# A change to a kernel

A Trainium2 kernel in Tile for eight cores. Each change is traced through the code before it is run; then its result is given, and at the end why.

## The inputs

From the reference program:

~~~python
kernel_name = 'mk_vit_tower_d1_tok_img768_r4_1944f4'
~~~

The reference program's inputs, by name, type and shape, before any split over the cores:

~~~text
x: bfloat16 [32, 3, 96, 96]
L0_tok_ln1_g: bfloat16 [768]
L0_tok_ln1_b: bfloat16 [768]
L0_tok_Wl: bfloat16 [768, 192]
L0_tok_bl: bfloat16 [192]
L0_tok_ln2_g: bfloat16 [192]
L0_tok_ln2_b: bfloat16 [192]
L0_attn_W_qkv: bfloat16 [192, 576]
L0_attn_b_qkv: bfloat16 [576]
L0_attn_W_out: bfloat16 [192, 192]
L0_attn_b_out: bfloat16 [192]
L0_ffn_w_router: bfloat16 [192, 8]
L0_ffn_wi: bfloat16 [8, 192, 768]
L0_ffn_wo: bfloat16 [8, 768, 192]
~~~

## The kernel

This version passes the check below.

~~~python
import ml_dtypes
import numpy as np
from concourse import mybir
from concourse.libnrt import PhysicalAddress, get_dma_mask_from_physical, logical_to_physical_core_id
BF = mybir.dt.bfloat16
F32 = mybir.dt.float32
ACT = mybir.ActivationFunctionType
ALU = mybir.AluOpType
AX = mybir.AxisListType
EPS = 1e-5
NEG = -30000.0
def input_shard_spec():
    return {"x": (("core_a", "core_b", "hbm"), None, None, None)}
class Consts:
    def __init__(self):
        self.cols, self.at, self.n = [], {}, 0
    def add(self, name, a):
        full = np.zeros((128, a.shape[1]), np.float32)
        full[: a.shape[0]] = a
        self.at[name] = (self.n, a.shape[0], a.shape[1])
        self.n += a.shape[1]
        self.cols.append(full)
    def array(self):
        return np.concatenate(self.cols, axis=1)
def make_consts():
    c = Consts()
    c.add("ident", np.eye(128))
    a = np.zeros((100, 36))
    pos = np.zeros((100, 72))
    for i in range(2):
        for q in range(36):
            a[64 * i + q, q + 1 :] = NEG
            pos[64 * i + q, 36 * i + q] = 1
    c.add("aneg", a)
    c.add("aneg3", np.concatenate([np.tile(a, (1, 3)), np.zeros((100, 20))], axis=1))
    c.add("pos", pos)
    sel = np.zeros((24, 8, 128))
    for g in range(8):
        for j in range(3):
            sel[3 * g + j, g, 36 * j : 36 * j + 36] = -1
    c.add("sel", sel.reshape(24, 1024))
    o = np.zeros((108, 2, 128))
    for p in range(108):
        j = p // 36
        for par in range(2):
            o[p, par, 48 * par + 16 * j : 48 * par + 16 * j + 16] = 1
    c.add("oblk", o.reshape(108, 256))
    c.add("tri", np.triu(np.ones((72, 72))))
    c.add("trs", np.triu(np.ones((72, 72)), 1))
    c.add("ones", np.ones((128, 96)))
    c.add("iota", np.tile(np.repeat(np.arange(1, 46), 8), (72, 1)))
    return c
def kernel(tc, ins, outs):
    nc = tc.nc
    out = outs[0]
    C = make_consts()
    cdram = nc.inline_tensor(C.array().astype(ml_dtypes.bfloat16), "cbf")
    km = np.zeros((128, 3), np.float32)
    for p in range(112):
        if p % 64 < 48:
            km[p, (p % 64) // 16] = 1
    fdram = nc.inline_tensor(np.concatenate([np.eye(128, dtype=np.float32), km], axis=1), "cf32")
    V, A, G, T, SP = nc.vector, nc.scalar, nc.gpsimd, nc.tensor, nc.sync
    with (
        tc.sbuf_pool(name="w", bufs=1) as wp,
        tc.psum_pool(name="ps", bufs=1) as pp,
    ):
        nbank = [0]
        def bank(i, shape, dt=F32):
            nbank[0] += 1
            return pp.tile(shape, dt, tag=f"b{i}", name=f"ps{nbank[0]}")
        def sb(shape, dt, name):
            return wp.tile(shape, dt, name=name)
        E = mybir.EngineType
        region = tc.manual_schedule(engines={E.PE, E.Activation, E.DVE, E.Pool})
        region.__enter__()
        xt = sb([112, 24, 96], BF, "xt")
        wg = sb([112, 8, 194], BF, "wg")
        fil = sb([128, 512], BF, "fil")
        selt = sb([16, 80], BF, "selt")
        V.memset(selt[:], 0.0)
        V.memset(fil[:].bitcast(F32), 0.0)
        V.memset(xt[32:64].bitcast(F32), 0.0)
        V.memset(wg[32:64].bitcast(F32), 0.0)
        def warm(b, n, cols=512):
            f = bank(b, [128, 512])
            for _ in range(n):
                T.matmul(f[:, 0:cols], fil[:, 0:128], fil[:, 0:cols], start=True, stop=True)
        x = ins["x"]
        Wl = ins["L0_tok_Wl"]
        wl = sb([48, 16, 192], BF, "wl")
        gb = sb([16, 2, 48], BF, "gb")
        wl_src = Wl[:, :].rearrange("(p k c) e -> c p k e", c=3, k=16)
        xv = x[:, :, :, :].rearrange("b c (hp p1) w -> c p1 b hp w", p1=16)
        def ldx(eng, c, b):
            eng.dma_start(out=xt[16 * c : 16 * c + 16, 6 * b : 6 * b + 6, :], in_=xv[c, :, b])
        def ldw(eng, c):
            eng.dma_start(out=wl[16 * c : 16 * c + 16], in_=wl_src[c])
        A.preload_act_table_set("natural_log_exp_and_others")
        G.dma_start(out=gb[:, 0], in_=ins["L0_tok_ln1_g"][:].rearrange("(p k) -> p k", p=16))
        G.affine_select(
            out=selt[:],
            in_=selt[:],
            compare_op=ALU.not_equal,
            fill=1.0,
            base=32,
            pattern=[[-1, 80]],
            channel_multiplier=1,
        )
        for c in range(3):
            ldw(SP, c)
        ldx(G, 0, 0)
        ldx(G, 1, 0)
        G.dma_start(out=gb[:, 1], in_=ins["L0_tok_ln1_b"][:].rearrange("(p k) -> p k", p=16))
        for c, b in ((2, 0), (2, 1), (0, 1), (2, 2), (0, 2), (0, 3), (2, 3)):
            ldx(SP, c, b)
        for c, b in ((1, 1), (1, 2), (1, 3)):
            ldx(G, c, b)
        bl = sb([1, 192], BF, "bl")
        g2 = sb([72, 192], BF, "g2")
        b2 = sb([72, 192], BF, "b2")
        G.dma_start(out=bl[:], in_=ins["L0_tok_bl"][:].rearrange("(o d) -> o d", o=1))
        cb = sb([128, C.n], BF, "cb")
        wr = sb([96, 2, 8], BF, "wr")
        cf = sb([128, 131], F32, "cf")
        wq = sb([97, 2, 576], BF, "wq")
        wo_ = sb([97, 2, 192], BF, "wout")
        SP.dma_start(out=wr[:], in_=ins["L0_ffn_w_router"][:, :].rearrange("(k p) c -> p k c", k=2))
        SP.dma_start(out=wo_[0:96], in_=ins["L0_attn_W_out"][:, :].rearrange("(k p) c -> p k c", k=2))
        SP.dma_start(out=cb[:], in_=cdram[:, :])
        SP.dma_start(out=wq[0:96], in_=ins["L0_attn_W_qkv"][:, :].rearrange("(k p) c -> p k c", k=2))
        SP.dma_start(out=cf[:], in_=fdram[:, :])
        G.dma_start(out=wo_[96:97, 1, :], in_=ins["L0_attn_b_out"][:].rearrange("(o d) -> o d", o=1))
        G.dma_start(out=g2[:], in_=ins["L0_tok_ln2_g"][:].partition_broadcast(72))
        G.dma_start(out=b2[:], in_=ins["L0_tok_ln2_b"][:].partition_broadcast(72))
        G.dma_start(out=wq[96:97, 1, :], in_=ins["L0_attn_b_qkv"][:].rearrange("(o d) -> o d", o=1))
        wi = sb([96, 8, 2, 768], BF, "wi")
        wo = sb([128, 8, 3, 2, 192], BF, "wo")
        for e in range(0, 8, 2):
            SP.dma_start(
                out=wi[:, e : e + 2].rearrange("p e k f -> p (e k) f"),
                in_=ins["L0_ffn_wi"][e : e + 2, :, :].rearrange("e (k p) f -> p (e k) f", k=2),
            )
        for e in range(0, 8, 2):
            SP.dma_start(
                out=wo[:, e : e + 2].rearrange("p e k s d -> p (e k) (s d)"),
                in_=ins["L0_ffn_wo"][e : e + 2, :, :].rearrange("e (k p s) d -> p (e k) (s d)", k=3, s=2),
            )
        def K(name):
            o, r, n = C.at[name]
            return cb[0:r, o : o + n]
        ident = K("ident")
        aneg, aneg3, pos = K("aneg"), K("aneg3"), K("pos")
        sel = K("sel").rearrange("p (g m) -> p g m", g=8)
        oblk = K("oblk").rearrange("p (a b) -> p a b", a=2)
        tri, trs = K("tri"), K("trs")
        o72 = K("ones")[0:72, 0:72]
        iota = K("iota").rearrange("p (c e) -> p c e", e=8)
        identf = cf[:, 0:128]
        kmask = cf[0:128, 128:131]
        eps = sb([128, 1], F32, "eps")
        V.memset(eps[:], EPS)
        on = sb([112, 96], BF, "on")
        V.memset(on[:], 1.0)
        V.memset(wg[0:48, :, 192:193], 1.0)
        V.memset(wg[64:112, :, 192:193], 1.0)
        xnT = sb([97, 2, 144], BF, "xnT")
        aT = sb([97, 2, 144], BF, "aT")
        xz = sb([97, 2, 3, 4, 128], BF, "xz")
        vblk = [sb([108, 2, 2, 2, 128], BF, f"vblk{pr}") for pr in range(2)]
        kb = [sb([128, 4, 128], BF, f"kb{hh}") for hh in range(2)]
        wqk = sb([97, 2, 2, 2, 128], BF, "wqk")
        wkm = sb([97, 2, 512], BF, "wkm")
        Gt = sb([72, 2, 8, 64], BF, "Gt")
        eo = sb([128, 4, 192], BF, "eo")
        ht = sb([128, 8, 6, 64], BF, "ht")
        every = sb([72, 7, 2, 192], BF, "every")
        def sm(name, shape, dt=F32):
            return wp.tile(shape, dt, name=name)
        def rstd_of(name, var_ap, shape):
            ln, r = sm(name + "l", shape), sm(name + "r", shape)
            A.activation(ln[:], var_ap, ACT.Ln, bias=eps[0:72])
            A.activation(r[:], ln[:], ACT.Exp, scale=-0.5)
            return r
        warm(7, 5)
        gp = bank(0, [48, 16])
        gq = bank(4, [48, 16])
        gbk = gb[:].rearrange("p g (k c) -> p g k c", c=3)
        def spread(dst, which):
            for c in range(3):
                T.matmul(dst[:], selt[:, 32 - 16 * c : 80 - 16 * c], gbk[:, which, :, c], start=(c == 0), stop=(c == 2))
        gs = sb([48, 16], F32, "gs")
        b1s = sb([48, 16], BF, "b1s")
        spread(gp, 0)
        V.tensor_copy(gs[:], gp[:])
        warm(7, 3)
        spread(gq, 1)
        for k in range(8):
            if k == 4:
                V.tensor_copy(b1s[:], gq[:])
            for s in range(2):
                o = wg[64 * s : 64 * s + 48, k, 0:192]
                i, g = wl[:, 8 * s + k], gs[:, 8 * s + k : 8 * s + k + 1]
                who = "VAVVAVVVAVVAVVAV"[2 * k + s]
                if who == "V":
                    V.tensor_scalar(o, i, g, None, ALU.mult)
                else:
                    A.activation(o, i, ACT.Copy, scale=g)
        Bp, cp_ = bank(1, [72, 192]), bank(3, [72, 192])
        for k in range(16):
            T.matmul(Bp[:], b1s[:, k : k + 1].to_broadcast([48, 72]), wl[:, k], start=(k == 0), stop=False)
        T.matmul(Bp[:], on[0:1, 0:72], bl[:], start=False, stop=True)
        for k in range(8):
            T.matmul(cp_[:], on[:, 0:72], wg[:, k, 0:192], start=(k == 0), stop=(k == 7))
        for hf in range(2):
            V.tensor_copy(xt[64:112, 12 * hf : 12 * hf + 12, 0:88], xt[0:48, 12 * hf : 12 * hf + 12, 8:96])
        xw = xt[:].rearrange("p r (w k) -> p (r w) k", k=16)
        y = [bank(i, [72, 193]) for i in (2, 6)]
        e2 = bank(0, [72, 2])
        Br, cs = sb([72, 192], F32, "Br"), sb([72, 192], F32, "cs")
        xsq, xs2 = [], []
        for t in range(2):
            xsq.append(sb([112, 72, 8], F32, f"xsq{t}"))
            xs2.append(sb([112, 72], BF, f"xs2{t}"))
            A.activation(xsq[t][:], xw[:, t::2, 0:8], ACT.Square)
        A.copy(cs[:], cp_[:])
        A.copy(Br[:], Bp[:])
        def y_of(t, ks):
            for k in ks:
                T.matmul(y[t][:], xw[:, t::2, k], wg[:, k, 0:193], start=(k == 0), stop=(k == 7))
        def e2_of(t):
            T.matmul(e2[:, t : t + 1], xs2[t][:], on[:, 0:1], start=True, stop=True)
        def red(t):
            with nc.allow_low_precision("partial sums of squares feed a bf16 matmul"):
                V.tensor_reduce(xs2[t][:], xsq[t][:], AX.X, ALU.add)
        def per_t(name, shape, dt=F32):
            return [sb(shape, dt, f"{name}{t}") for t in range(2)]
        nmu, msq, var = per_t("nmu", [72, 1]), per_t("msq", [72, 1]), per_t("var", [72, 1])
        z, yy, u, h, hc = (per_t(n, [72, 192]) for n in ("z", "yy", "u", "h", "hc"))
        lnt, r1, r2, r3w = per_t("lnt", [72, 3]), per_t("r1", [72, 1]), per_t("r2", [72, 1]), per_t("r3w", [72, 96])
        st2, st3 = per_t("st2", [72, 6]), per_t("st3", [72, 6])
        mv2, mv3 = per_t("mv2", [72, 2]), per_t("mv3", [72, 2])
        def nmu_of(t):
            V.tensor_scalar(nmu[t][:], y[t][:, 192:193], -1.0 / 768, None, ALU.mult)
        def msq_of(t):
            V.scalar_tensor_tensor(msq[t][:], y[t][:, 192:193], -1.0 / 768, nmu[t][:], ALU.mult, ALU.mult)
        def mom(t):
            nmu_of(t)
            msq_of(t)
        def var_of(t):
            V.scalar_tensor_tensor(var[t][:], e2[:, t : t + 1], 1.0 / 768, msq[t][:], ALU.mult, ALU.subtract)
            A.activation(lnt[t][:, 0:1], var[t][:], ACT.Ln, bias=eps[0:72])
            A.activation(r1[t][:], lnt[t][:, 0:1], ACT.Exp, scale=-0.5)
        def z_of(t):
            V.scalar_tensor_tensor(z[t][:], cs[:], nmu[t][:], y[t][:, 0:192], ALU.mult, ALU.add)
        def yy_of(t):
            V.scalar_tensor_tensor(yy[t][:], z[t][:], r1[t][:], Br[:], ALU.mult, ALU.add)
        def ln2(t):
            V.bn_stats(st2[t][:], yy[t][:])
        def ln2b(t):
            V.bn_aggr(mv2[t][:], st2[t][:])
            A.activation(lnt[t][:, 1:2], mv2[t][:, 1:2], ACT.Ln, bias=eps[0:72])
            A.activation(r2[t][:], lnt[t][:, 1:2], ACT.Exp, scale=-0.5)
        def u_of(t):
            V.scalar_tensor_tensor(u[t][:], yy[t][:], mv2[t][:, 0:1], g2[:], ALU.subtract, ALU.mult)
        def h_of(t):
            V.scalar_tensor_tensor(h[t][:], u[t][:], r2[t][:], b2[:], ALU.mult, ALU.add)
        def ln3(t):
            V.bn_stats(st3[t][:], h[t][:])
        def ln3b(t):
            V.bn_aggr(mv3[t][:], st3[t][:])
            A.activation(lnt[t][:, 2:3], mv3[t][:, 1:2], ACT.Ln, bias=eps[0:72])
            A.activation(r3w[t][:], lnt[t][:, 2:3].to_broadcast([72, 96]), ACT.Exp, scale=-0.5)
        def hc_of(t):
            V.tensor_scalar(hc[t][:], h[t][:], mv3[t][:, 0:1], None, ALU.subtract)
        wrs = bank(5, [96, 8])
        woT = bank(4, [96, 2, 2, 98], BF)
        wrc = sb([96, 2, 8], F32, "wrc")
        wrp = sb([96, 2, 2, 8], BF, "wrp")
        woTs = sb([96, 2, 2, 98], BF, "woTs")
        wrss = sb([96, 8], F32, "wrss")
        y_of(0, range(8))
        red(0)
        mom(0)
        z_of(0)
        y_of(1, range(4))
        e2_of(0)
        var_of(0)
        y_of(1, range(4, 8))
        red(1)
        for kc in range(2):
            T.matmul(wrs[:], on[0:96, :], wr[:, kc], start=(kc == 0), stop=(kc == 1))
        for dh in range(2):
            for kc in range(2):
                r = 96 + kc
                T.transpose(woT[:, dh, kc, 0:r], wo_[0:r, kc, 96 * dh : 96 * dh + 96], ident[0:r, 0:r])
        A.copy(wrss[:], wrs[:])
        e2_of(1)
        nmu_of(1)
        yy_of(0)
        msq_of(1)
        z_of(1)
        var_of(1)
        A.copy(woTs[:, :, 0, 0:96], woT[:, :, 0, 0:96])
        A.copy(woTs[:, :, 1, 0:97], woT[:, :, 1, 0:97])
        warm(7, 13)
        G.memset(xnT[96:97, 1, :], 1.0)
        G.memset(aT[96:97, 1, :], 1.0)
        for hh in range(2):
            G.memset(kb[hh][:].bitcast(F32), 0.0)
        G.tensor_scalar(wrss[:], wrss[:], 1.0 / 192, None, ALU.mult)
        G.tensor_tensor(
            out=wrc[:], in0=wr[:], in1=wrss[:].unsqueeze(1).to_broadcast([96, 2, 8]), op=ALU.subtract
        )
        G.tensor_copy(wrp[:, :, 0], wrc[:])
        G.tensor_tensor(out=wrp[:, :, 1], in0=wrc[:], in1=wrp[:, :, 0], op=ALU.subtract)
        for pr in range(2):
            G.memset(vblk[pr][:].bitcast(F32), 0.0)
        G.memset(xz[:].bitcast(F32), 0.0)
        for j in range(3):
            G.memset(xz[96:97, 1, j, :, 36 * j : 36 * j + 36], 1.0)
        G.memset(wqk[:].bitcast(F32), 0.0)
        G.memset(wkm[:].bitcast(F32), 0.0)
        for kc in range(2):
            r = 96 + kc
            src = wq[0:r, kc, 288:384].rearrange("p (a j c) -> p a j c", a=2, j=3)
            for a in range(2):
                dst = wkm[0:r, kc, 64 * a : 64 * a + 432].rearrange("p (j x) -> p j x", x=144)[:, :, 0:16]
                G.tensor_copy(dst, src[:, a])
            for qk in range(2):
                src = wq[0:r, kc, 192 * qk : 192 * qk + 192].rearrange("p (h a c) -> p h a c", h=2, a=2)
                dst = wqk[0:r, kc, qk].rearrange("p h (a c) -> p h a c", a=2)[:, :, :, 0:48]
                if qk == 0:
                    G.tensor_scalar(dst, src, 0.25, None, ALU.mult)
                else:
                    G.tensor_copy(dst, src)
        ln2(0)
        ln2b(0)
        u_of(0)
        yy_of(1)
        ln2(1)
        h_of(0)
        ln2b(1)
        ln3(0)
        u_of(1)
        ln3b(0)
        h_of(1)
        hc_of(0)
        ln3(1)
        wrf = sb([97, 2, 2, 8], F32, "wrf")
        wor = sb([97, 2, 2, 8], BF, "wor")
        S = [bank(1 + par, [100, 2, 2, 3, 36]) for par in range(2)]
        for par in range(2):
            T.matmul(
                S[par][:].rearrange("p h t j k -> p (h t j) k"),
                ident[0:100, 0:100],
                aneg.unsqueeze(1).to_broadcast([100, 12, 36]),
                start=True,
                stop=True,
            )
        warm(7, 2)
        htp = [bank((0, 4)[t], [96, 3, 72]) for t in range(2)]
        hT = per_t("hT", [96, 2, 72])
        def to_T(t):
            for kc in range(2):
                T.transpose(htp[t][:, kc], hc[t][:, 96 * kc : 96 * kc + 96], identf[0:72, 0:72])
        def to_xnT(t):
            T.matmul(htp[t][:, 2], r3w[t][:], identf[0:72, 0:72], start=True, stop=True)
            V.tensor_tensor(
                out=xnT[0:96, :, t::2],
                in0=hT[t][:],
                in1=htp[t][:, 2].unsqueeze(1).to_broadcast([96, 2, 72]),
                op=ALU.mult,
            )
        to_T(0)
        A.copy(hT[0][:], htp[0][:, 0:2])
        ln3b(1)
        hc_of(1)
        to_xnT(0)
        to_T(1)
        A.copy(hT[1][:], htp[1][:, 0:2])
        warm(7, 1)
        to_xnT(1)
        for j in range(3):
            G.tensor_copy(
                xz[0:96, :, j, :, 36 * j : 36 * j + 36],
                xnT[0:96].rearrange("p c (i q) -> p c i q", i=4),
            )
        qs = [sb([128, 144], BF, f"qs{hh}") for hh in range(2)]
        kp, kq = bank(7, [128, 144]), bank(6, [128, 3, 144])
        qp = [bank((3, 0)[hh], [128, 144]) for hh in range(2)]
        xnr = [xnT[0 : 96 + kc, kc] for kc in range(2)]
        def proj(dst, w):
            for kc in range(2):
                T.matmul(dst, w(kc, 96 + kc), xnr[kc], start=(kc == 0), stop=(kc == 1))
        proj(kp[:], lambda kc, r: wqk[0:r, kc, 1, 0])
        V.tensor_tensor(
            out=kb[0][:, :, 0:108].rearrange("p i (j k) -> p i j k", j=3),
            in0=kp[:].rearrange("p (i k) -> p i k", i=4).unsqueeze(2).to_broadcast([128, 4, 3, 36]),
            in1=kmask.unsqueeze(1).unsqueeze(3).to_broadcast([128, 4, 3, 36]),
            op=ALU.mult,
        )
        proj(qp[0][:], lambda kc, r: wqk[0:r, kc, 0, 0])
        A.copy(qs[0][:], qp[0][:])
        for j in range(3):
            proj(kq[:, j], lambda kc, r: wkm[0:r, kc, 128 * j : 128 * j + 128])
        A.copy(
            kb[1][:, :, 0:108].rearrange("p i (j k) -> p i j k", j=3),
            kq[:].rearrange("p j (i k) -> p i j k", i=4),
        )
        proj(qp[1][:], lambda kc, r: wqk[0:r, kc, 0, 1])
        V.tensor_copy(qs[1][:], qp[1][:])
        op = [bank((5, 4)[t], [72, 192]) for t in range(2)]
        for t in range(2):
            T.matmul(op[t][:], identf[0:72, 0:72], h[t][:], start=True, stop=True)
        mx = sb([100, 2, 2, 2, 3], BF, "mx")
        def s_of(hh):
            for im in range(4):
                for par in range(2):
                    t, i, b = im // 2, im % 2, 64 * par
                    T.matmul(
                        S[par][64 * i : 64 * i + 36, hh, t],
                        qs[hh][b : b + 48, 36 * im : 36 * im + 36],
                        kb[hh][b : b + 48, im, 0:108],
                        start=False,
                        stop=True,
                        skip_group_check=True,
                    )
            for par in range(2):
                V.tensor_reduce(mx[:, par, :, hh], S[par][:, hh], AX.X, ALU.max)
        s_of(0)
        s_of(1)
        wrr = bank(7, [97, 2, 2, 8])
        for kc in range(2):
            r = 96 + kc
            for dh in range(2):
                T.matmul(
                    wrr[0:r, kc], woTs[:, dh, kc, 0:r], wrp[:, dh], start=(dh == 0), stop=(dh == 1)
                )
        A.copy(wrf[0:96, 0], wrr[0:96, 0])
        A.copy(wrf[0:97, 1], wrr[0:97, 1])
        for kc in range(2):
            r = 96 + kc
            G.tensor_tensor(out=wrf[0:r, kc, 0], in0=wrf[0:r, kc, 0], in1=wrf[0:r, kc, 1], op=ALU.add)
            G.tensor_copy(wor[0:r, kc, 0], wrf[0:r, kc, 0])
            G.tensor_tensor(out=wor[0:r, kc, 1], in0=wrf[0:r, kc, 0], in1=wor[0:r, kc, 0], op=ALU.subtract)
        st_ = [bank((3, 6)[par], [128, 2, 4, 36]) for par in range(2)]
        for par in range(2):
            T.matmul(
                st_[par][:].rearrange("p h (t i) q -> p (h t) (i q)", t=2),
                aneg3,
                pos.unsqueeze(1).to_broadcast([100, 4, 72]),
                start=True,
                stop=True,
            )
        for hh in range(2):
            for im in range(4):
                for par in range(2):
                    b = 64 * par
                    T.matmul(
                        st_[par][:, hh, im],
                        kb[hh][b : b + 48, im],
                        qs[hh][b : b + 48, 36 * im : 36 * im + 36],
                        start=False,
                        stop=True,
                        skip_group_check=True,
                    )
        vps = [bank((7, 0)[pr], [128, 2, 4, 3, 16]) for pr in range(2)]
        def v_of(im):
            for j in range(3):
                for kc in range(2):
                    r = 96 + kc
                    T.matmul(
                        vps[im // 2][:, im % 2, :, j],
                        xz[0:r, kc, j, im],
                        wq[0:r, kc, 384:576].rearrange("p (g j d) -> p g j d", g=4, j=3)[:, :, j],
                        start=(kc == 0),
                        stop=(kc == 1),
                    )
        def v_out(pr, eng):
            for par in range(2):
                base = vblk[pr][:].rearrange("p i h a c -> p (i h) (a c)")
                eng(
                    base[:, :, 176 * par : 176 * par + 48],
                    vps[pr][0:108].rearrange("p i (h a) j d -> p (i h) a (j d)", h=2)[:, :, par],
                )
        v_of(0)
        v_of(1)
        v_out(0, A.copy)
        mxT = sb([24, 100], BF, "mxT")
        tp = bank(1, [24, 100], BF)
        T.transpose(tp[:], mx[:].rearrange("p a t h j -> p (a t h j)"), ident[0:100, 0:100])
        V.tensor_copy(mxT[:], tp[:])
        v_of(2)
        v_of(3)
        v_out(1, V.tensor_copy)
        pT = [sb([128, 2, 4, 36], BF, f"pT{par}") for par in range(2)]
        for hh in range(2):
            for par in range(2):
                for t in range(2):
                    for i in range(2):
                        T.matmul(
                            st_[par][:, hh, 2 * t + i],
                            sel[:, 4 * par + 2 * t + hh],
                            mxT[:, 64 * i : 64 * i + 36],
                            start=False,
                            stop=True,
                            skip_group_check=True,
                        )
                A.activation(pT[par][:, hh], st_[par][:, hh], ACT.Exp)
        dn, av = bank(2, [128, 2, 144]), bank(1, [128, 2, 144])
        ld, rd = per_t("ld", [96, 144]), per_t("rd", [96, 144])
        for hh in range(2):
            for par in range(2):
                T.matmul(
                    dn[:, hh],
                    oblk[:, par],
                    pT[par][0:108, hh].rearrange("p i q -> p (i q)"),
                    start=(par == 0),
                    stop=(par == 1),
                )
            A.activation(ld[hh][:], dn[0:96, hh], ACT.Ln)
        for hh in range(2):
            A.activation(rd[hh][:], ld[hh][:], ACT.Exp, scale=-1.0)
        for hh in range(2):
            for im in range(4):
                for par in range(2):
                    T.matmul(
                        av[:, hh, 36 * im : 36 * im + 36],
                        vblk[im // 2][:, im % 2, hh, par],
                        pT[par][0:108, hh, im],
                        start=(par == 0),
                        stop=(par == 1),
                    )
            V.tensor_tensor(out=aT[0:96, hh], in0=av[0:96, hh], in1=rd[hh][:], op=ALU.mult)
        raw = bank(3, [72, 2, 8])
        T.matmul(raw[:], fil[0:72, 0:72], fil[0:72, 0:16], start=True, stop=True)
        for t in range(2):
            for kc in range(2):
                T.matmul(
                    raw[:, t], hT[t][:, kc], wrc[:, kc], start=False, stop=True, skip_group_check=True
                )
        warm(7, 3)
        def logit(hh):
            r = 96 + hh
            for t in range(2):
                for pt in range(2):
                    T.matmul(
                        raw[:, t],
                        aT[0:r, hh, t::2],
                        wor[0:r, hh, pt],
                        start=False,
                        stop=True,
                        skip_group_check=True,
                    )
        def oproj(hh):
            r = 96 + hh
            for t in range(2):
                T.matmul(
                    op[t][:], aT[0:r, hh, t::2], wo_[0:r, hh], start=False, stop=True, skip_group_check=True
                )
        logit(0)
        oproj(0)
        logit(1)
        oproj(1)
        warm(7, 1)
        xn2 = per_t("xn2", [72, 192], BF)
        top = sb([72, 2, 8], F32, "top")
        M = sb([72, 2, 2, 8], BF, "M")
        st4, mv4 = sm("st4", [72, 2, 6]), sm("mv4", [72, 2, 2])
        for t in range(2):
            V.max(top[:, t], raw[:, t])
        V.tensor_tensor(
            out=M[:],
            in0=raw[:].unsqueeze(2).to_broadcast([72, 2, 2, 8]),
            in1=top[:, :, 0:2].unsqueeze(3).to_broadcast([72, 2, 2, 8]),
            op=ALU.is_equal,
        )
        for t in range(2):
            V.bn_stats(st4[:, t], op[t][:])
        for t in range(2):
            V.bn_aggr(mv4[:, t], st4[:, t])
        r4 = rstd_of("r4", mv4[:, :, 1], [72, 2])
        pb = bank(6, [72, 2, 2, 8])
        T.matmul(
            pb[:].rearrange("p t k e -> p t (k e)"),
            tri,
            M[:, 0].rearrange("p k e -> p (k e)").unsqueeze(1).to_broadcast([72, 2, 16]),
            start=True,
            stop=True,
        )
        T.matmul(pb[:, 0], trs, M[:, 1], start=False, stop=True, skip_group_check=True)
        T.matmul(pb[:, 1], tri, M[:, 1], start=False, stop=True, skip_group_check=True)
        for t in range(2):
            T.matmul(
                pb[:, :, 1],
                o72,
                M[:, t, 0].unsqueeze(1).to_broadcast([72, 2, 8]),
                start=False,
                stop=True,
                skip_group_check=True,
            )
        warm(7, 5)
        D = per_t("D", [72, 45, 8], BF)
        G.memset(Gt[:].bitcast(F32), 0.0)
        G.memset(ht[:].bitcast(F32), 0.0)
        G.memset(every[:].bitcast(F32), 0.0)
        pm = sb([72, 2, 2, 8], F32, "pm")
        pf = sb([72, 2, 8], BF, "pf")
        V.tensor_tensor(out=pm[:], in0=pb[:], in1=M[:], op=ALU.mult)
        V.tensor_tensor(out=pf[:], in0=pm[:, :, 0], in1=pm[:, :, 1], op=ALU.add)
        nb, nm = sm("nb", [72, 2]), sm("nm", [72, 2])
        for t in range(2):
            V.tensor_tensor(
                out=D[t][:],
                in0=iota,
                in1=pf[:, t].unsqueeze(1).to_broadcast([72, 45, 8]),
                op=ALU.is_equal,
            )
        V.scalar_tensor_tensor(nb[:], mv4[:, :, 0], -1.0, r4[:], ALU.mult, ALU.mult)
        A.activation(xn2[1][:], op[1][:], ACT.Identity, bias=nb[:, 1:2], scale=r4[:, 1:2])
        V.tensor_scalar(xn2[0][:], op[0][:], mv4[:, 0, 0:1], r4[:, 0:1], ALU.subtract, ALU.mult)
        V.scalar_tensor_tensor(nm[:], top[:, :, 0], -1.0, r4[:], ALU.mult, ALU.mult)
        ein = sb([96, 2, 8, 45], BF, "ein")
        eps_ = [bank((0, 6)[kc], [96, 45, 8]) for kc in range(2)]
        for t in range(2):
            for kc in range(2):
                T.matmul(
                    eps_[kc][:], xn2[t][:, 96 * kc : 96 * kc + 96], D[t][:], start=(t == 0), stop=(t == 1)
                )
        warm(7, 1)
        ex, den = sb([72, 2, 8], F32, "ex"), sm("den", [72, 2])
        for t in range(2):
            A.activation(
                ex[:, t],
                raw[:, t],
                ACT.Exp,
                bias=nm[:, t : t + 1],
                scale=r4[:, t : t + 1],
                accum_out=den[:, t : t + 1],
            )
        for eh in range(2):
            for kc in range(2):
                (V.tensor_copy if kc else A.copy)(
                    ein[:, kc, 4 * eh : 4 * eh + 4],
                    eps_[kc][:].rearrange("p c e -> p e c")[:, 4 * eh : 4 * eh + 4],
                )
        rden = sm("rden", [72, 2])
        V.reciprocal(rden[:], den[:])
        gate = sb([72, 2, 8], BF, "gate")
        V.tensor_tensor(out=gate[:], in0=ex[:], in1=rden[:].unsqueeze(2).to_broadcast([72, 2, 8]), op=ALU.mult)
        for t in range(2):
            G.tensor_tensor(
                out=Gt[:, t, :, 0:45],
                in0=D[t][:].rearrange("p c e -> p e c"),
                in1=gate[:, t].unsqueeze(2).to_broadcast([72, 8, 45]),
                op=ALU.mult,
            )
        cT = sb([128, 4, 2, 72], BF, "cT")
        for e in range(8):
            hp = bank((1, 2, 3, 7)[e % 4], [128, 6, 45])
            for f in range(6):
                kk, s = f // 2, f % 2
                for kc in range(2):
                    T.matmul(
                        hp[:, f],
                        wi[:, e, kc, 256 * kk + s : 256 * kk + 256 : 2],
                        ein[:, kc, e],
                        start=(kc == 0),
                        stop=(kc == 1),
                    )
            if e % 2:
                V.tensor_scalar(ht[:, e, :, 0:45], hp[:], 0.0, None, ALU.max)
            else:
                A.activation(ht[:, e, :, 0:45], hp[:], ACT.Relu)
        cp = bank(0, [128, 4, 2, 72], BF)
        for pr in range(4):
            for t in range(2):
                T.transpose(
                    cp[:, pr, t], Gt[:, t, 2 * pr : 2 * pr + 2].rearrange("p e s -> p (e s)"), ident[0:72, 0:72]
                )
        A.copy(cT[:], cp[:])
        zps = [bank((6, 1, 2, 3)[pr], [128, 192]) for pr in range(4)]
        for pr in range(4):
            for f in range(6):
                kk, s = f // 2, f % 2
                for j in range(2):
                    T.matmul(
                        zps[pr][64 * j : 64 * j + 64],
                        ht[:, 2 * pr + j, f],
                        wo[:, 2 * pr + j, kk, s],
                        start=(f == 0),
                        stop=(f == 5),
                        skip_group_check=True,
                    )
            (A.copy if pr % 2 else V.tensor_copy)(eo[:, pr], zps[pr][:])
        res = sb([72, 2, 192], BF, "res")
        for pr in range(4):
            for t in range(2):
                T.matmul(op[t][:], cT[:, pr, t], eo[:, pr], start=False, stop=True, skip_group_check=True)
        V.tensor_copy(res[:, 0], op[0][:])
        A.copy(res[:, 1], op[1][:])
        region.__exit__(None, None, None)
        with tc.collective(replica_groups=[list(range(8))], shared_outs=[every[:]], sems=1) as cc:
            for arm in tc.SwitchCoreId([mybir.EngineType.Pool], n=128):
                rank = arm.logical % 8
                total = 0
                if rank == 0:
                    cc.wait_entry_barrier(synchronizes=[every[:]])
                    for r in range(1, 8):
                        src = logical_to_physical_core_id(arm.logical - rank + r)
                        total += bin(get_dma_mask_from_physical(src, arm.pa.phys)).count("1")
                    cc.wait_inc(cc.sems[0], total, acquire=[every[:]])
                else:
                    dst = PhysicalAddress.from_phys(logical_to_physical_core_id(arm.logical - rank))
                    cc.remote_dma(
                        every[:, rank - 1],
                        res[:],
                        remote_sem=cc.sems[0],
                        pid=dst.pnc,
                        routing_id=dst.rid,
                        dma_engine_mask=get_dma_mask_from_physical(arm.pa.phys, dst.phys),
                    )
        ov = out[:, :, :].rearrange("(r i) n d -> r (i n d)", r=8).rearrange("r (p f) -> p r f", p=72)
        SP.dma_start(out=ov[:, 0], in_=res[:].rearrange("p t d -> p (t d)"))
        SP.dma_start(out=ov[:, 1:8], in_=every[:].rearrange("p r t d -> p r (t d)"))
~~~

## The check

Each version is built for the chip and then run in the instruction-level simulator with its race detector on. The run must end, and the outputs must be finite and agree with the reference within bounds. A version can fail by a data race, a semaphore race, a deadlock, NaN or inf, wrong values, a read of memory that it has not written, or a refusal by the build. The simulator fills memory that was never written with NaN and refuses most reads of bytes that still belong to an earlier tile. Tile gives a tile its slot at its first write; tiles of one tag take their slots in the order in which the code first writes them, while other ready work may be reordered; a deadlock over slots is found when the kernel is built.

## Change 1, to the kernel above

~~~diff
--- before.py
+++ after.py
@@ -58,7 +58,7 @@
     km = np.zeros((128, 3), np.float32)
     for p in range(112):
         if p % 64 < 48:
-            km[p, (p % 64) // 16] = 1
+            km[p, (p % 64) // 16] = 0.25
     fdram = nc.inline_tensor(np.concatenate([np.eye(128, dtype=np.float32), km], axis=1), "cf32")
     V, A, G, T, SP = nc.vector, nc.scalar, nc.gpsimd, nc.tensor, nc.sync
     with (
@@ -182,6 +182,12 @@
             A.activation(ln[:], var_ap, ACT.Ln, bias=eps[0:72])
             A.activation(r[:], ln[:], ACT.Exp, scale=-0.5)
             return r
+        A.copy(
+            xz[:].rearrange("p c j i m -> p (c j i m)").bitcast(F32).rearrange("p (a b) -> p a b", b=256),
+            fil[0:97].bitcast(F32).unsqueeze(1).to_broadcast([97, 6, 256]),
+        )
+        V.memset(wqk[:].bitcast(F32), 0.0)
+        V.memset(wkm[:].bitcast(F32), 0.0)
         warm(7, 5)
         gp = bank(0, [48, 16])
         gq = bank(4, [48, 16])
@@ -295,32 +301,20 @@
                 r = 96 + kc
                 T.transpose(woT[:, dh, kc, 0:r], wo_[0:r, kc, 96 * dh : 96 * dh + 96], ident[0:r, 0:r])
         A.copy(wrss[:], wrs[:])
-        e2_of(1)
-        nmu_of(1)
-        yy_of(0)
-        msq_of(1)
-        z_of(1)
-        var_of(1)
-        A.copy(woTs[:, :, 0, 0:96], woT[:, :, 0, 0:96])
-        A.copy(woTs[:, :, 1, 0:97], woT[:, :, 1, 0:97])
-        warm(7, 13)
         G.memset(xnT[96:97, 1, :], 1.0)
         G.memset(aT[96:97, 1, :], 1.0)
         for hh in range(2):
             G.memset(kb[hh][:].bitcast(F32), 0.0)
+        for pr in range(2):
+            G.memset(vblk[pr][:].bitcast(F32), 0.0)
+        for j in range(3):
+            G.memset(xz[96:97, 1, j, :, 36 * j : 36 * j + 36], 1.0)
         G.tensor_scalar(wrss[:], wrss[:], 1.0 / 192, None, ALU.mult)
         G.tensor_tensor(
             out=wrc[:], in0=wr[:], in1=wrss[:].unsqueeze(1).to_broadcast([96, 2, 8]), op=ALU.subtract
         )
         G.tensor_copy(wrp[:, :, 0], wrc[:])
         G.tensor_tensor(out=wrp[:, :, 1], in0=wrc[:], in1=wrp[:, :, 0], op=ALU.subtract)
-        for pr in range(2):
-            G.memset(vblk[pr][:].bitcast(F32), 0.0)
-        G.memset(xz[:].bitcast(F32), 0.0)
-        for j in range(3):
-            G.memset(xz[96:97, 1, j, :, 36 * j : 36 * j + 36], 1.0)
-        G.memset(wqk[:].bitcast(F32), 0.0)
-        G.memset(wkm[:].bitcast(F32), 0.0)
         for kc in range(2):
             r = 96 + kc
             src = wq[0:r, kc, 288:384].rearrange("p (a j c) -> p a j c", a=2, j=3)
@@ -330,12 +324,35 @@
             for qk in range(2):
                 src = wq[0:r, kc, 192 * qk : 192 * qk + 192].rearrange("p (h a c) -> p h a c", h=2, a=2)
                 dst = wqk[0:r, kc, qk].rearrange("p h (a c) -> p h a c", a=2)[:, :, :, 0:48]
-                if qk == 0:
-                    G.tensor_scalar(dst, src, 0.25, None, ALU.mult)
-                else:
-                    G.tensor_copy(dst, src)
+                G.tensor_copy(dst, src)
+        e2_of(1)
+        nmu_of(1)
+        yy_of(0)
+        msq_of(1)
+        z_of(1)
+        var_of(1)
+        A.copy(woTs[:, :, 0, 0:96], woT[:, :, 0, 0:96])
+        A.copy(woTs[:, :, 1, 0:97], woT[:, :, 1, 0:97])
+        warm(7, 8)
+        wrr = bank(3, [97, 2, 2, 8])
+        for kc in range(2):
+            r = 96 + kc
+            for dh in range(2):
+                T.matmul(
+                    wrr[0:r, kc], woTs[:, dh, kc, 0:r], wrp[:, dh], start=(dh == 0), stop=(dh == 1)
+                )
+        warm(7, 5)
         ln2(0)
         ln2b(0)
+        wrf = sb([97, 2, 2, 8], F32, "wrf")
+        wor = sb([97, 2, 2, 8], BF, "wor")
+        A.copy(wrf[0:96, 0], wrr[0:96, 0])
+        A.copy(wrf[0:97, 1], wrr[0:97, 1])
+        for kc in range(2):
+            r = 96 + kc
+            G.tensor_tensor(out=wrf[0:r, kc, 0], in0=wrf[0:r, kc, 0], in1=wrf[0:r, kc, 1], op=ALU.add)
+            G.tensor_copy(wor[0:r, kc, 0], wrf[0:r, kc, 0])
+            G.tensor_tensor(out=wor[0:r, kc, 1], in0=wrf[0:r, kc, 0], in1=wor[0:r, kc, 0], op=ALU.subtract)
         u_of(0)
         yy_of(1)
         ln2(1)
@@ -347,40 +364,45 @@
         h_of(1)
         hc_of(0)
         ln3(1)
-        wrf = sb([97, 2, 2, 8], F32, "wrf")
-        wor = sb([97, 2, 2, 8], BF, "wor")
-        S = [bank(1 + par, [100, 2, 2, 3, 36]) for par in range(2)]
-        for par in range(2):
-            T.matmul(
-                S[par][:].rearrange("p h t j k -> p (h t j) k"),
-                ident[0:100, 0:100],
-                aneg.unsqueeze(1).to_broadcast([100, 12, 36]),
-                start=True,
-                stop=True,
-            )
+        S = [[bank(((1, 2), (7, 3))[hh][par], [100, 2, 3, 36]) for par in range(2)] for hh in range(1)]
+        def s_mask(hh):
+            for par in range(2):
+                T.matmul(
+                    S[hh][par][:].rearrange("p t j k -> p (t j) k"),
+                    ident[0:100, 0:100],
+                    aneg.unsqueeze(1).to_broadcast([100, 6, 36]),
+                    start=True,
+                    stop=True,
+                )
+        s_mask(0)
         warm(7, 2)
-        htp = [bank((0, 4)[t], [96, 3, 72]) for t in range(2)]
+        htp = [bank((0, 6)[t], [96, 2, 72]) for t in range(2)]
+        r3p = bank(3, [96, 2, 72])
         hT = per_t("hT", [96, 2, 72])
+        op = [bank((5, 4)[t], [72, 192]) for t in range(2)]
+        def op_h(t):
+            T.matmul(op[t][:], identf[0:72, 0:72], h[t][:], start=True, stop=True)
         def to_T(t):
             for kc in range(2):
                 T.transpose(htp[t][:, kc], hc[t][:, 96 * kc : 96 * kc + 96], identf[0:72, 0:72])
         def to_xnT(t):
-            T.matmul(htp[t][:, 2], r3w[t][:], identf[0:72, 0:72], start=True, stop=True)
+            T.matmul(r3p[:, t], r3w[t][:], identf[0:72, 0:72], start=True, stop=True)
             V.tensor_tensor(
                 out=xnT[0:96, :, t::2],
                 in0=hT[t][:],
-                in1=htp[t][:, 2].unsqueeze(1).to_broadcast([96, 2, 72]),
+                in1=r3p[:, t].unsqueeze(1).to_broadcast([96, 2, 72]),
                 op=ALU.mult,
             )
         to_T(0)
-        A.copy(hT[0][:], htp[0][:, 0:2])
+        A.copy(hT[0][:], htp[0][:])
         ln3b(1)
         hc_of(1)
         to_xnT(0)
         to_T(1)
-        A.copy(hT[1][:], htp[1][:, 0:2])
-        warm(7, 1)
+        A.copy(hT[1][:], htp[1][:])
+        op_h(0)
         to_xnT(1)
+        op_h(1)
         for j in range(3):
             G.tensor_copy(
                 xz[0:96, :, j, :, 36 * j : 36 * j + 36],
@@ -404,22 +426,23 @@
         A.copy(qs[0][:], qp[0][:])
         for j in range(3):
             proj(kq[:, j], lambda kc, r: wkm[0:r, kc, 128 * j : 128 * j + 128])
-        A.copy(
+        A.activation(
             kb[1][:, :, 0:108].rearrange("p i (j k) -> p i j k", j=3),
             kq[:].rearrange("p j (i k) -> p i j k", i=4),
+            ACT.Copy,
+            scale=0.25,
         )
         proj(qp[1][:], lambda kc, r: wqk[0:r, kc, 0, 1])
         V.tensor_copy(qs[1][:], qp[1][:])
-        op = [bank((5, 4)[t], [72, 192]) for t in range(2)]
-        for t in range(2):
-            T.matmul(op[t][:], identf[0:72, 0:72], h[t][:], start=True, stop=True)
+        S.append([bank((7, 3)[par], [100, 2, 3, 36]) for par in range(2)])
+        s_mask(1)
         mx = sb([100, 2, 2, 2, 3], BF, "mx")
         def s_of(hh):
             for im in range(4):
                 for par in range(2):
                     t, i, b = im // 2, im % 2, 64 * par
                     T.matmul(
-                        S[par][64 * i : 64 * i + 36, hh, t],
+                        S[hh][par][64 * i : 64 * i + 36, t],
                         qs[hh][b : b + 48, 36 * im : 36 * im + 36],
                         kb[hh][b : b + 48, im, 0:108],
                         start=False,
@@ -427,24 +450,10 @@
                         skip_group_check=True,
                     )
             for par in range(2):
-                V.tensor_reduce(mx[:, par, :, hh], S[par][:, hh], AX.X, ALU.max)
+                V.tensor_reduce(mx[:, par, :, hh], S[hh][par][:], AX.X, ALU.max)
         s_of(0)
         s_of(1)
-        wrr = bank(7, [97, 2, 2, 8])
-        for kc in range(2):
-            r = 96 + kc
-            for dh in range(2):
-                T.matmul(
-                    wrr[0:r, kc], woTs[:, dh, kc, 0:r], wrp[:, dh], start=(dh == 0), stop=(dh == 1)
-                )
-        A.copy(wrf[0:96, 0], wrr[0:96, 0])
-        A.copy(wrf[0:97, 1], wrr[0:97, 1])
-        for kc in range(2):
-            r = 96 + kc
-            G.tensor_tensor(out=wrf[0:r, kc, 0], in0=wrf[0:r, kc, 0], in1=wrf[0:r, kc, 1], op=ALU.add)
-            G.tensor_copy(wor[0:r, kc, 0], wrf[0:r, kc, 0])
-            G.tensor_tensor(out=wor[0:r, kc, 1], in0=wrf[0:r, kc, 0], in1=wor[0:r, kc, 0], op=ALU.subtract)
-        st_ = [bank((3, 6)[par], [128, 2, 4, 36]) for par in range(2)]
+        st_ = [bank((0, 6)[par], [128, 2, 4, 36]) for par in range(2)]
         for par in range(2):
             T.matmul(
                 st_[par][:].rearrange("p h (t i) q -> p (h t) (i q)", t=2),
@@ -465,7 +474,7 @@
                         stop=True,
                         skip_group_check=True,
                     )
-        vps = [bank((7, 0)[pr], [128, 2, 4, 3, 16]) for pr in range(2)]
+        vps = [bank((1, 2)[pr], [128, 2, 4, 3, 16]) for pr in range(2)]
         def v_of(im):
             for j in range(3):
                 for kc in range(2):
@@ -487,60 +496,63 @@
         v_of(0)
         v_of(1)
         v_out(0, A.copy)
-        mxT = sb([24, 100], BF, "mxT")
-        tp = bank(1, [24, 100], BF)
+        mxT = sb([24, 128], BF, "mxT")
+        tp = bank(7, [24, 100], BF)
         T.transpose(tp[:], mx[:].rearrange("p a t h j -> p (a t h j)"), ident[0:100, 0:100])
-        V.tensor_copy(mxT[:], tp[:])
+        V.tensor_copy(mxT[:, 0:100], tp[:])
         v_of(2)
         v_of(3)
         v_out(1, V.tensor_copy)
         pT = [sb([128, 2, 4, 36], BF, f"pT{par}") for par in range(2)]
+        mxi = mxT[:].rearrange("p (i q) -> p i q", i=2)[:, :, 0:36]
+        for par in range(2):
+            for hh in range(2):
+                for t in range(2):
+                    T.matmul(
+                        st_[par][:, hh, 2 * t : 2 * t + 2],
+                        sel[:, 4 * par + 2 * t + hh],
+                        mxi,
+                        start=False,
+                        stop=True,
+                        skip_group_check=True,
+                    )
         for hh in range(2):
             for par in range(2):
-                for t in range(2):
-                    for i in range(2):
-                        T.matmul(
-                            st_[par][:, hh, 2 * t + i],
-                            sel[:, 4 * par + 2 * t + hh],
-                            mxT[:, 64 * i : 64 * i + 36],
-                            start=False,
-                            stop=True,
-                            skip_group_check=True,
-                        )
                 A.activation(pT[par][:, hh], st_[par][:, hh], ACT.Exp)
-        dn, av = bank(2, [128, 2, 144]), bank(1, [128, 2, 144])
+        dn = [bank((3, 7)[hh], [128, 144]) for hh in range(2)]
+        av = [bank((1, 2)[hh], [128, 144]) for hh in range(2)]
         ld, rd = per_t("ld", [96, 144]), per_t("rd", [96, 144])
         for hh in range(2):
             for par in range(2):
                 T.matmul(
-                    dn[:, hh],
+                    dn[hh][:],
                     oblk[:, par],
                     pT[par][0:108, hh].rearrange("p i q -> p (i q)"),
                     start=(par == 0),
                     stop=(par == 1),
                 )
-            A.activation(ld[hh][:], dn[0:96, hh], ACT.Ln)
+            A.activation(ld[hh][:], dn[hh][0:96], ACT.Ln)
         for hh in range(2):
             A.activation(rd[hh][:], ld[hh][:], ACT.Exp, scale=-1.0)
         for hh in range(2):
             for im in range(4):
                 for par in range(2):
                     T.matmul(
-                        av[:, hh, 36 * im : 36 * im + 36],
+                        av[hh][:, 36 * im : 36 * im + 36],
                         vblk[im // 2][:, im % 2, hh, par],
                         pT[par][0:108, hh, im],
                         start=(par == 0),
                         stop=(par == 1),
                     )
-            V.tensor_tensor(out=aT[0:96, hh], in0=av[0:96, hh], in1=rd[hh][:], op=ALU.mult)
-        raw = bank(3, [72, 2, 8])
+            V.tensor_tensor(out=aT[0:96, hh], in0=av[hh][0:96], in1=rd[hh][:], op=ALU.mult)
+        raw = bank(0, [72, 2, 8])
         T.matmul(raw[:], fil[0:72, 0:72], fil[0:72, 0:16], start=True, stop=True)
         for t in range(2):
             for kc in range(2):
                 T.matmul(
                     raw[:, t], hT[t][:, kc], wrc[:, kc], start=False, stop=True, skip_group_check=True
                 )
-        warm(7, 3)
+        warm(6, 1)
         def logit(hh):
             r = 96 + hh
             for t in range(2):
@@ -581,7 +593,7 @@
         for t in range(2):
             V.bn_aggr(mv4[:, t], st4[:, t])
         r4 = rstd_of("r4", mv4[:, :, 1], [72, 2])
-        pb = bank(6, [72, 2, 2, 8])
+        pb = bank(3, [72, 2, 2, 8])
         T.matmul(
             pb[:].rearrange("p t k e -> p t (k e)"),
             tri,
@@ -622,7 +634,7 @@
         V.tensor_scalar(xn2[0][:], op[0][:], mv4[:, 0, 0:1], r4[:, 0:1], ALU.subtract, ALU.mult)
         V.scalar_tensor_tensor(nm[:], top[:, :, 0], -1.0, r4[:], ALU.mult, ALU.mult)
         ein = sb([96, 2, 8, 45], BF, "ein")
-        eps_ = [bank((0, 6)[kc], [96, 45, 8]) for kc in range(2)]
+        eps_ = [bank((2, 6)[kc], [96, 45, 8]) for kc in range(2)]
         for t in range(2):
             for kc in range(2):
                 T.matmul(
@@ -658,7 +670,7 @@
             )
         cT = sb([128, 4, 2, 72], BF, "cT")
         for e in range(8):
-            hp = bank((1, 2, 3, 7)[e % 4], [128, 6, 45])
+            hp = bank((1, 3, 7, 2)[e % 4], [128, 6, 45])
             for f in range(6):
                 kk, s = f // 2, f % 2
                 for kc in range(2):
@@ -680,7 +692,7 @@
                     cp[:, pr, t], Gt[:, t, 2 * pr : 2 * pr + 2].rearrange("p e s -> p (e s)"), ident[0:72, 0:72]
                 )
         A.copy(cT[:], cp[:])
-        zps = [bank((6, 1, 2, 3)[pr], [128, 192]) for pr in range(4)]
+        zps = [bank((6, 1, 3, 7)[pr], [128, 192]) for pr in range(4)]
         for pr in range(4):
             for f in range(6):
                 kk, s = f // 2, f % 2
~~~

### Trace

1. Hunks in order.
 - `km` entries become 0.25; they reach `kmask` in `cf`.
 - New early zeroing: `xz` by `A.copy` from `fil`, `wqk` and `wkm` by `V.memset`.
 - The Pool block moves before `e2_of(1)`; its zeroing of `xz`, `wqk` and `wkm` goes, and the 0.25 on `wqk` q goes.
 - `wrr` (now b3), `wrf` and `wor` move up.
 - `S` splits into four tiles: b1, b2, then b7, b3.
 - `htp` goes to b0/b6, new `r3p` to b3, and `op` is written earlier (b5/b4).
 - The `kb[1]` copy gets scale 0.25.
 - `st_` goes to b0/b6, `vps` to b1/b2, `mxT` widens to 128, `tp` goes to b7, and the `sel` matmuls are merged over i.
 - `dn` splits to b3/b7, `av` to b1/b2; `raw` goes to b0, the warm after `raw` to b6, `pb` to b3, `eps_` to b2/b6; `hp` is permuted and `zps` goes to b6/b1/b3/b7.

2. Is 0.25 applied exactly once per score? Before, `wqk` q held 0.25·Wq including the bias row, for both h. Now q is plain. `kb[0]` is `kp * kmask`, with `kmask` 0.25 on its own 16-row group. `kb[1]` comes from `kq` through `ACT.Copy, scale=0.25`. Both `S` and `st_` use `kb` against `qs`. `kmask` has no other reader. A power of two shifts only the exponent, so the scores are unchanged.

3. Shapes of the new zeroing. `xz` has 2·3·4·128 = 3072 bf16 per partition, 1536 fp32 words, and (6, 256) covers them. `fil` is 512 bf16, 256 words, broadcast over 6. ScalarE reads and writes SBUF here, which is legal. `fil` was zeroed by `V.memset(fil[:].bitcast(F32), 0.0)` earlier, a dependency Tile tracks. On all 97 rows this precedes `G.memset(xz[96:97, 1, j, ...], 1.0)`, so the ones survive. `wqk` and `wkm` are zeroed whole on Vector before Pool copies parts of them; the cross-engine write order is a tracked WAW.

4. Does the moved Pool block read anything unwritten? It reads `wrss`, whose `A.copy(wrss[:], wrs[:])` stands just above, then `wr` and `wq`, whose DMAs come earlier. `wrp` is written there. `wrr` later reads `woTs[:, dh, kc, 0:r]`; the two `A.copy(woTs...)` lines stand before it and write 0:96 for kc=0 and 0:97 for kc=1, exactly the r of each trip.
 The `wrr` output at kc=0 covers 96 rows; the read `wrr[0:96, 0]` matches. Row 96 of kc=0 is neither written nor read. `wrf` and `wor` are allocated before use, and `wor` is ready long before `logit`.

5. Slots: each tag has one buffer, so a new tile's first write waits for the previous tile's last access, and it is safe if it comes, in code order, after that access. The scheduled engines follow the written order, so where this holds for every tag there is no deadlock over slots.
 - b0: `gp`, `e2` (last `var_of(1)`), `htp[0]` (last `hT[0]` copy), `qp[1]` (last `qs[1]` copy), `st_[0]` (last exp), `raw` (last `ex`), `cp`.
 - b1: `Bp`, `S[0][0]` (reduce in `s_of(0)`), `vps[0]` (`v_out(0)`), `av[0]` (`aT`), `hp` 0 and 4, `zps[1]`.
 - b2: `y[0]` (`z_of(0)`), `S[0][1]`, `vps[1]`, `av[1]`, `eps_[0]` (both `ein` halves), `hp` 3 and 7.
 - b3: `cp_`, `wrr` (`wrf` copies), `r3p` (`to_xnT(1)`), `qp[0]`, `S[1][1]`, `dn[0]`, `pb` (`pm`), `hp` 1 and 5, `zps[2]`.

6. Remaining tags.
 - b4: `gq`, `woT` (`woTs` copies), `op[1]` at `op_h(1)`. b5: `wrs`, `op[0]` at `op_h(0)`.
 - b6: `y[1]` (`z_of(1)`), `htp[1]`, `kq`, `st_[1]`, `warm(6, 1)`, `eps_[1]`, `zps[0]`. The warm follows both exps.
 - b7: warms, `kp` (`kb[0]`), `S[1][0]`, `tp` (`mxT` copy), `dn[1]` (Ln), warms, `hp` 2 and 6, `zps[3]`.
 Could `S[1]` have taken b7 and b3 before `kp` and `r3p`? The first comprehension is `for hh in range(1)`, and the second pair is appended after `qs[1]` is copied. No lifetimes interleave.

7. Accumulation in `S`. `s_mask(0)` writes 6·36 = 216 columns on 100 partitions with `start=True`; the Trainium skill's PSUM page says this clears the bank over the quadrants written and sets bits for its columns. `s_of(0)` then adds at partitions 64·i to 64·i+35, columns t·108 to t·108+107. First trip im=0: i=0, t=0; im=2: i=0, t=1; im=3: i=1, t=1, partitions 64–99, columns 108–215. All lie inside the mask. The row tiles: par 0 reads partitions 0–47 and writes only `S[hh][0]`, par 1 reads 64–111 and writes only `S[hh][1]`, so the two row tiles keep separate banks. `s_mask(1)` touches other banks than the `s_of(0)` sums. The reduce takes [100,2,3,36] to `mx[:, par, :, hh]`, [100,2,3]; rows 36–63 were written by the mask as zeros.

8. `r3p` holds both t in one bank. `to_xnT(1)` opens with `start=True` and clears the bits of column set 0, whose data is complete, so nothing is lost. Could TensorE write column 1 while Vector reads column 0? Both are the one tile `r3p`, and Tile serializes same-bank pairs of engines within a tensor. Its contents [96,72] per t match `in1` broadcast to [96,2,72].

9. `op_h` opens `op[t]` with `start=True`; `oproj` and the final product add with `start=False`. Nothing else is put in b4 or b5 in between, so the bits stand. `h[t]` is complete: `h_of(1)` precedes.

10. Merged `sel` matmul. `mxT` [24,128] viewed as (2,64), sliced to 36, names columns 0–35 and 64–99; `V.tensor_copy(mxT[:, 0:100], tp[:])` wrote 0–99, so the unwritten 100–127 are not read. The output `st_[par][:, hh, 2t:2t+2]` is [128,2,36], 72 columns, matching. Index 4·par+2·t+hh matches the `p (a t h j)` packing. All additions precede the exp reads.

11. `dn[hh]` and `av[hh]` are whole tiles of 144 columns; 576 bytes each. The reads `dn[hh][0:96]` and `av[hh][0:96]` fall in rows written by 128-column operands. In `av` each im group finishes par 0 and 1 before the next starts, so a later bit clear harms nothing. `raw` is opened over all 16 columns by the zero `fil` product before its adds.

12. Space: the largest new PSUM tile is 864 bytes, and `mxT` grows by 56 bytes. Nothing reads the output of the removed warms, so no value left with them.

13. No fault was found. The riskiest new access is the reuse of b7 and b3 by `S[1]`, closed by `S.append(...)` standing after the reads of `kp` and `qp[0]`; next is the strided `mxT` read, closed by the 0:100 copy. The forecast is that the version passes.

Verdict before the run: it passes the check (chance of passing: 91 in 100).

### Result

The version passed the check.

## Why change 1 passed

A near version read memory that it had not written, or went out of bounds:

~~~text
concourse.bass_interp.WorkerFailure: Worker process crashed during simulation: 1 (exit code 1), 2 (exit code 1), 3 (exit code 1), 4 (exit code 1), 5 (exit code 1), 6 (exit code 1), 7 (exit code 1), 8 (exit code 1)
Worker 1 raised RuntimeError: Attempt to read data for sbuf tensor wrp_298 (id: 78) accessed memory that's uninitialized
(The other workers' errors are in this exception's `raised`, and on stderr.)
~~~

From that version to this one:

~~~diff
--- before.py
+++ after.py
@@ -302,4 +302,28 @@
                 T.transpose(woT[:, dh, kc, 0:r], wo_[0:r, kc, 96 * dh : 96 * dh + 96], ident[0:r, 0:r])
         A.copy(wrss[:], wrs[:])
+        G.memset(xnT[96:97, 1, :], 1.0)
+        G.memset(aT[96:97, 1, :], 1.0)
+        for hh in range(2):
+            G.memset(kb[hh][:].bitcast(F32), 0.0)
+        for pr in range(2):
+            G.memset(vblk[pr][:].bitcast(F32), 0.0)
+        for j in range(3):
+            G.memset(xz[96:97, 1, j, :, 36 * j : 36 * j + 36], 1.0)
+        G.tensor_scalar(wrss[:], wrss[:], 1.0 / 192, None, ALU.mult)
+        G.tensor_tensor(
+            out=wrc[:], in0=wr[:], in1=wrss[:].unsqueeze(1).to_broadcast([96, 2, 8]), op=ALU.subtract
+        )
+        G.tensor_copy(wrp[:, :, 0], wrc[:])
+        G.tensor_tensor(out=wrp[:, :, 1], in0=wrc[:], in1=wrp[:, :, 0], op=ALU.subtract)
+        for kc in range(2):
+            r = 96 + kc
+            src = wq[0:r, kc, 288:384].rearrange("p (a j c) -> p a j c", a=2, j=3)
+            for a in range(2):
+                dst = wkm[0:r, kc, 64 * a : 64 * a + 432].rearrange("p (j x) -> p j x", x=144)[:, :, 0:16]
+                G.tensor_copy(dst, src[:, a])
+            for qk in range(2):
+                src = wq[0:r, kc, 192 * qk : 192 * qk + 192].rearrange("p (h a c) -> p h a c", h=2, a=2)
+                dst = wqk[0:r, kc, qk].rearrange("p h (a c) -> p h a c", a=2)[:, :, :, 0:48]
+                G.tensor_copy(dst, src)
         e2_of(1)
         nmu_of(1)
@@ -319,28 +343,4 @@
                 )
         warm(7, 5)
-        G.memset(xnT[96:97, 1, :], 1.0)
-        G.memset(aT[96:97, 1, :], 1.0)
-        for hh in range(2):
-            G.memset(kb[hh][:].bitcast(F32), 0.0)
-        G.tensor_scalar(wrss[:], wrss[:], 1.0 / 192, None, ALU.mult)
-        G.tensor_tensor(
-            out=wrc[:], in0=wr[:], in1=wrss[:].unsqueeze(1).to_broadcast([96, 2, 8]), op=ALU.subtract
-        )
-        G.tensor_copy(wrp[:, :, 0], wrc[:])
-        G.tensor_tensor(out=wrp[:, :, 1], in0=wrc[:], in1=wrp[:, :, 0], op=ALU.subtract)
-        for pr in range(2):
-            G.memset(vblk[pr][:].bitcast(F32), 0.0)
-        for j in range(3):
-            G.memset(xz[96:97, 1, j, :, 36 * j : 36 * j + 36], 1.0)
-        for kc in range(2):
-            r = 96 + kc
-            src = wq[0:r, kc, 288:384].rearrange("p (a j c) -> p a j c", a=2, j=3)
-            for a in range(2):
-                dst = wkm[0:r, kc, 64 * a : 64 * a + 432].rearrange("p (j x) -> p j x", x=144)[:, :, 0:16]
-                G.tensor_copy(dst, src[:, a])
-            for qk in range(2):
-                src = wq[0:r, kc, 192 * qk : 192 * qk + 192].rearrange("p (h a c) -> p h a c", h=2, a=2)
-                dst = wqk[0:r, kc, qk].rearrange("p h (a c) -> p h a c", a=2)[:, :, :, 0:48]
-                G.tensor_copy(dst, src)
         ln2(0)
         ln2b(0)
~~~

The place where this version could most easily have broken is the early `wrr` product. Its matmuls `woTs[:, dh, kc, 0:r], wrp[:, dh]` moved up to just after `warm(7, 8)`, so `wrp` must be written above them in the code. It is: the Pool block now stands right after `A.copy(wrss[:], wrs[:])`, and it holds `G.tensor_copy(wrp[:, :, 0], wrc[:])` and the subtraction that fills `wrp[:, :, 1]`.

In the near version that block stood after `warm(7, 5)`, below the `wrr` matmuls. They then read `wrp` before any instruction had written it, and the message names exactly that: "sbuf tensor wrp_298 ... accessed memory that's uninitialized". The lines that differ are this one block, moved, with its `vblk` and `xz` memsets placed earlier inside it.

The deciding rule is this: Tile builds dependencies from the order in which the accesses are traced. A read traced before the write gets no edge from that write; the simulator fills unwritten memory with NaN, and here it refused the read of `wrp`. In the kernel before the change, `wrr` stood after `s_of(1)`, far below the Pool block, which protected it.

The other operand is covered too: both `A.copy(woTs...)` lines stand above the product.

The trace in hindsight. The forecast was right. Step 4 decided it: "`wrp` is written there. `wrr` later reads", with both `woTs` copies before the product. That is the order the near version broke.

Step 13 ranks the reuse of b7 and b3 by `S[1]` as riskiest, a judgement; the near version broke at `wrp` instead.

Recounted against the code, the slot lists of steps 5 and 6 hold. Steps 6 and 13 close the reuse of b7 and b3 by where `S.append(...)` stands; a tile takes its slot at its first write, here in `s_mask(1)`, which stands after the same reads, so the conclusion holds.

The pass settles, for the simulator, the slot order, the merged `sel` product and the shared `r3p` bank; the chip: not run.

To carry over. When a consumer is hoisted in a Tile kernel, check for each of its operands that the writing lines also stand above its new place, since a read traced before its write gets no dependency on it.
